# A change to a kernel

A Trainium2 kernel in raw Bass. Each change is traced through the code before it is run; then its result is given, and at the end why.

## The inputs

The reference program's inputs, by name, type and shape:

~~~text
x: float32 [625, 512]
src: int32 [20000]
dst: int32 [20000]
edge_type_8: int32 [20000]
L0_gnn_W_self: float32 [512, 512]
L0_gnn_b_self: float32 [512]
L0_gnn_W_rel: float32 [16, 512, 512]
L0_gnn_b_rel: float32 [16, 512]
L0_ffn_router_w: float32 [8, 512]
L0_ffn_router_b: float32 [8]
L0_ffn_fc1_w: float32 [8, 2048, 512]
L0_ffn_fc1_b: float32 [8, 2048]
L0_ffn_fc2_w: float32 [8, 512, 1024]
L0_ffn_fc2_b: float32 [8, 512]
~~~

## The kernel

This version passes the check below. Parts that the changes do not touch are left out, as marked.

~~~python
from contextlib import ExitStack
import concourse.bass as bass
from concourse import mybir
F32 = mybir.dt.float32
F16 = mybir.dt.float16
I32 = mybir.dt.int32
U32 = mybir.dt.uint32
ACT = mybir.ActivationFunctionType
ALU = mybir.AluOpType
AX_X = mybir.AxisListType.X
P = 128
NODES = 625
D = 512
KD = D // P
NT = (NODES + P - 1) // P
PADDED = NT * P
LAST = NODES - (NT - 1) * P
EDGES = 20000
RELS = 8
EXPERTS = 8
HID = 1024
KH = HID // P
EP = 125
EC = EDGES // EP
EDGE_CHUNKS = (EDGES + NT * (P - 1)) // P
COLS_PER_REL = EC // RELS
COLS_PER_TILE = COLS_PER_REL // NT
RING = 20
HALF = RING // 2
# ... lines 30 to 32 left out
CH = 1024
REL_CHUNKS = 2
GNN_CHUNKS = REL_CHUNKS * (2 * RELS + 1)
# ... lines 36 to 49 stand in the diff
            return ctx.enter_context(nc.sbuf_tensor(name, shape, dt))
        def sem(name):
            return ctx.enter_context(nc.semaphore(name))
        x_sb = sb("x_sb", [P, NT, D], F32)
        xT_hi = sb("xT_hi", [P, KD, PADDED], F16)
        xT_lo = sb("xT_lo", [P, KD, PADDED], F16)
        w_raw = sb("w_raw", [P, RAW, CH], F32)
        w_hi = sb("w_hi", [P, SLOTS, CH], F16)
        w_lo = sb("w_lo", [P, SLOTS, CH], F16)
# ... lines 59 to 62 left out
        def part(cols):
            cut[0] += cols
            return scratch[:, cut[0] - cols:cut[0]]
# ... lines 66 to 78 left out
        place_i = edge_part(2, I32)
        lo_i = edge_part(2, I32)
        rel_f = edge_part(1, F32)[:, 0, :]
        in_bucket = edge_part(2 * NT, F32).rearrange("p (l b) c -> p l b c", l=2)
# ... lines 83 to 94 stand in the diff
        count = sb("count", [P, NT, 2 * RELS], F32)
        b_self_row = w_lo[:, KH + 1, :].bitcast(F32)
        ident = sb("ident", [P, P], F32)
        zeros = sb("zeros", [P, D], F16)
        iota_f = sb("iota_f", [P, 176], F32)
        iota_h = sb("iota_h", [P, 176], F16)
        iota_i = sb("iota_i", [P, 176], I32)
        before = sb("before", [P, P], F32)
        ones = sb("ones", [P, EC], F32)
# ... lines 104 to 117 left out
        bank_f = sb("bank_f", [1, 2, EDGE_CHUNKS], F32)
        bank_i = sb("bank_i", [1, 2, EDGE_CHUNKS + 3], I32)
# ... lines 120 to 126 stand in the diff
        rw_raw = sb("rw_raw", [P, KD * EXPERTS], F32)
        rw_hi = sb("rw_hi", [P, KD * EXPERTS], F16)
        rw_lo = sb("rw_lo", [P, KD * EXPERTS], F16)
        rb_row = sb("rb_row", [P, EXPERTS], F32)
        logits = sb("logits", [P, NT, EXPERTS], F32)
        top = sb("top", [P, NT, 8], F32)
# ... lines 133 to 148 stand in the diff
        s_edges = sem("edges_loaded")
        s_small = sem("small_loaded")
        s_raw = [sem(f"w_raw_loaded{s}") for s in range(RAW)]
        s_const = sem("consts_ready")
        s_pool = sem("pool_chain")
# ... lines 154 to 156 left out
        s_xn = sem("xn_ready")
        s_xT = sem("xn_transposed")
        s_xhi = sem("xT_hi_ready")
        s_xlo = sem("xT_lo_ready")
        s_whi = sem("w_hi_ready")
        s_wlo = sem("w_lo_ready")
# ... lines 163 to 167 left out
        s_dec = sem("list_decoded")
# ... lines 169 to 187 left out
        s_cw = sem("cw_ready")
# ... lines 189 to 206 stand in the diff
                sp.dma_start(edge_in[0:EP, n, :], a.rearrange("(p c) -> p c", c=EC)).then_inc(s_edges, 16)
            sp.dma_start(x_sb[:, 0:NT - 1, :],
                         x[0:(NT - 1) * P, :].rearrange("(t p) d -> p t d", p=P)).then_inc(s_x, 16)
            sp.wait_ge(s_xpad, 1)
            sp.dma_start(x_sb[0:LAST - 1, NT - 1, :], x[(NT - 1) * P:NODES - 1, :]).then_inc(s_x, 16)
            sp.dma_start(x_sb[LAST - 1:LAST, NT - 1, :], x[NODES - 1:NODES, :]).then_inc(s_x, 16)
            def load_gnn(chunk, slot):
                sp.dma_start(w_raw[:, slot, :], gnn_w[bass.ds(chunk, 1), :, :].rearrange("a p c -> p (a c)"))\
                    .then_inc(s_raw[slot], 16)
# ... lines 216 to 221 stand in the diff
            sp.dma_start(b1[:, :], fc1_b).then_inc(s_small, 16)
            sp.dma_start(b2[:, :], fc2_b).then_inc(s_small, 16)
            def relation(r, q):
                sp.wait_ge(s_wlo, 2 * r + 2)
                load_gnn(2 * r + 2, 2 * (1 - q))
                load_gnn(2 * r + 3, 2 * (1 - q) + 1)
                sp.wait_ge(s_rlo, NT * (r + 1))
# ... lines 229 to 233 left out
            with sp.Fori(0, EXPERTS * SLOTS // RAW) as i:
                for s in range(RAW):
                    sp.wait_ge(s_wlo, GNN_CHUNKS - RAW + RAW * i + s + 1)
                    sp.dma_start(w_raw[:, s, :],
# ... lines 238 to 244 stand in the diff
                    sp.dma_start(out[t * P:NODES - 1, :], acc[0:LAST - 1, t, :]).then_inc(s_out, 16)
                    sp.dma_start(out[NODES - 1:NODES, :], acc[LAST - 1:LAST, t, :]).then_inc(s_out, 16)
            sp.wait_ge(s_store[0], 16 * RELS)
            sp.wait_ge(s_store[1], 16 * RELS)
            sp.wait_ge(s_out, 16 * (NT + 1))
        @block.gpsimd
        def _(pool):
            links = [0]
            def link(ins):
                links[0] += 1
                ins.then_inc(s_pool, 1)
                pool.wait_ge(s_pool, links[0])
            link(pool.memset(ident[:, :], 0.0))
            pool.affine_select(out=ident[:, :], in_=ident[:, :], compare_op=ALU.not_equal, fill=1.0, base=0,
                               pattern=[[-1, P]], channel_multiplier=1).then_inc(s_const, 1)
            link(pool.memset(before[:, :], 0.0))
            pool.affine_select(out=before[:, :], in_=before[:, :], compare_op=ALU.is_ge, fill=1.0, base=0,
                               pattern=[[-1, P]], channel_multiplier=1).then_inc(s_const, 1)
            link(pool.iota(iota_i[:, :], pattern=[[1, 176]], base=0, channel_multiplier=0))
            link(pool.tensor_copy(iota_f[:, :], iota_i[:, :]))
# ... lines 265 to 270 stand in the diff
                    .then_inc(s_gat[slot], 16)
            def gather_half(l, a, h, batch, summed):
                if summed is not None:
                    pool.wait_ge(s_seg, summed)
                    pool.sem_inc(s_idx, 1)
                at = l * EDGE_CHUNKS + RING * a + HALF * h
# ... lines 277 to 280 left out
                pool.sem_inc(s_pool, 1)
# ... lines 282 to 284 left out
            for l in range(2):
                pool.wait_ge(s_dec, l + 1)
                for q in range(2):
                    pool.wait_ge(s_store[q], 16 * (RELS // 2) * (l + 1))
                base = l * (4 * turns - 2 + 1)
# ... lines 290 to 292 left out
                first = base + 2 * (1 + l)
                with pool.Fori(1, turns) as a:
                    for h in range(2):
                        gather_half(l, a, h, 4 * a + (first - 4 + 2 * (h + 1)),
                                    RING * a + (l * EDGE_CHUNKS - RING + HALF * (h + 1)))
                if l == 1:
                    pool.wait_ge(s_seg, EDGE_CHUNKS)
                pool.tensor_copy(ring_idx[:, RING:RING + 1],
# ... lines 301 to 311 stand in the diff
                for t in range(NT):
                    act.wait_ge(s_xT, NT * n + t + 1)
# ... lines 314 to 319 stand in the diff
            act.wait_ge(s_small, 16 * 5)
            act.activation(rw_hi[:, :], rw_raw[:, :], ACT.Copy, scale=SW).then_inc(s_rwh, 1)
            def relation(r, q, i):
                for t in range(NT):
                    if t >= NT - 2:
                        slot = 2 * (1 - q) + t - (NT - 2)
# ... lines 326 to 331 left out
                    act.activation(rows_out[:, q, t, 0:D], ps[:, 5 + (q + t) % 2, :], ACT.Copy,
                                   scale=SH / (SX * SW)).then_inc(s_rhi, 1)
# ... lines 334 to 338 left out
            for t in range(NT):
# ... lines 340 to 374 stand in the diff
            def link(ins):
# ... lines 376 to 385 stand in the diff
                    if n == 0:
# ... lines 387 to 393 left out
                dve.tensor_scalar(rstd[:, :], mv[:, :, 1], LN_EPS, None, ALU.add).then_inc(s_var, 1)
                dve.wait_ge(s_std, n + 1)
                link(dve.reciprocal(rstd[:, :], std[:, :]))
# ... lines 397 to 402 stand in the diff
                    dve.wait_ge(s_xhi, NT * n + t + 1)
                    dve.scalar_tensor_tensor(
                        out=xT_lo[:, :, t * P:(t + 1) * P],
# ... lines 406 to 411 stand in the diff
                        low(t - 1)
                low(NT - 1)
            dve.memset(x_sb[96:P, NT - 1, :], 0.0).then_inc(s_xpad, 1)
            layer_norm_part(0)
            split_lo(0, 0, 1)
# ... lines 417 to 423 stand in the diff
            dve.tensor_copy(place[E, :, :], edge_l[E, :, :])
# ... lines 425 to 441 left out
            early = ps[:, 7, 0:2 * NT].rearrange("p (l b) -> p l b", l=2)
            total = ps[:, 7, 16:16 + 2 * NT].rearrange("p (l b) -> p l b", l=2)
# ... lines 444 to 486 left out
            def dest_hots(l, j, slots):
                for n, s in enumerate(slots):
                    dve.tensor_scalar(dest_hot[:, s, :], iota_h[:, 0:P], dest_f[:, l, bass.ds(j + n, 1)], None,
                                      ALU.is_equal).then_inc(s_dhot, 1)
            def relation(r, q, first, second):
                for t in range(NT):
                    if t >= NT - 2:
                        slot = 2 * (1 - q) + t - (NT - 2)
# ... lines 495 to 503 left out
                    dve.scalar_tensor_tensor(out=rows_out[:, q, t, D:2 * D], in0=ps[:, 5 + (q + t) % 2, :],
                                             scalar=SH / (SX * SW), in1=rows_out[:, q, t, 0:D],
                                             op0=ALU.mult, op1=ALU.subtract).then_inc(s_rlo, 1)
            def decode(l):
                dve.wait_ge(s_sorted, EC * (l + 1))
                node = ps[:, 7, 0:2 * EDGE_CHUNKS:2]
# ... lines 510 to 512 left out
                link(dve.tensor_scalar(part_i[:, 1, :], code_i[:, :], 8, None, ALU.logical_shift_right))
# ... lines 514 to 523 stand in the diff
                relation(2 * i, 0, False, None)
# ... lines 525 to 533 left out
            dve.wait_ge(s_seg, EDGE_CHUNKS)
# ... lines 535 to 539 left out
            dve.scalar_tensor_tensor(out=rw_lo[:, :], in0=rw_raw[:, :], scalar=SW, in1=rw_hi[:, :],
                                     op0=ALU.mult, op1=ALU.subtract).then_inc(s_rwl, 1)
# ... lines 542 to 546 left out
            with dve.Fori(0, 4) as i:
                for g in range(0, SEG, 4):
                    dve.wait_ge(s_seg, SEG * i + (EDGE_CHUNKS - SEG + g + 4))
                    dest_hots(1, SEG * i + g, range(g, g + 4))
            dest_hots(1, EDGE_CHUNKS - 1, [SEG])
            dve.wait_ge(s_seg, 2 * EDGE_CHUNKS)
            dve.tensor_scalar(count[:, :, :], ps[:, 7, COUNTS:COUNTS + 2 * RELS * NT].rearrange(
                "p (t r) -> p t r", t=NT), SH, None, ALU.mult).then_inc(s_cnt, 1)
            dve.wait_ge(s_cntt, 1)
            dve.tensor_copy(countT[:, 0:4 * P], ps[0:2 * RELS, 5, :])
            dve.tensor_copy(countT[:, 4 * P:], ps[0:2 * RELS, 6, 0:P]).then_inc(s_cntc, 1)
# ... lines 558 to 562 left out
            for t in range(NT):
                ins = dve.scalar_tensor_tensor(out=x_sb[:, t, :], in0=self_sb(t), scalar=0.0,
# ... lines 565 to 570 stand in the diff
                                               scalar=1.0 / (SX * SW), in1=rb_row[:, :],
                                               op0=ALU.mult, op1=ALU.add)
# ... lines 573 to 575 left out
            link(ins)
# ... lines 577 to 632 stand in the diff
                n = 0
# ... lines 634 to 648 left out
            pe.wait_ge(s_const, 5)
# ... lines 650 to 733 left out
            for t in range(NT):
                to = ps[0:2 * RELS, 5, t * P:(t + 1) * P] if t < 4 else ps[0:2 * RELS, 6, 0:P]
# ... lines 736 to 746 left out
            pe.wait_ge(s_dec, 2)
            for t in range(NT):
                ins = product(ps[:, 7, t * EXPERTS:(t + 1) * EXPERTS],
                              lambda k: (xT_hi[:, k, t * P:(t + 1) * P], xT_lo[:, k, t * P:(t + 1) * P]),
                              lambda k: (rw_hi[:, k * EXPERTS:(k + 1) * EXPERTS],
# ... lines 752 to 758 stand in the diff
                if t >= 3:
                    ins.then_inc(s_cwt, 1)
# ... lines 761 to 803 stand in the diff
    import concourse.bacc as bacc
    from concourse.bass_utils import run_bass_kernel_spmd
    gnn = np.concatenate([np.asarray(L0_gnn_W_rel), np.asarray(L0_gnn_W_self)[None]])
    gnn = gnn.transpose(0, 2, 1).reshape(2 * RELS + 1, 2, 2, P, D).transpose(0, 1, 3, 2, 4)
    gnn = gnn.reshape(GNN_CHUNKS, P, CH)
    fc1 = np.asarray(L0_ffn_fc1_w).reshape(EXPERTS, 2, KH, P, KD, P).transpose(0, 2, 5, 4, 1, 3)
# ... lines 810 to 828 stand in the diff
    nc = bacc.Bacc("TRN2", target_bir_lowering=False, num_devices=1)
    arrays, args = {}, []
    for name, a in named.items():
        a = np.ascontiguousarray(a)
        arrays[f"in_{name}"] = a
        args.append(nc.dram_tensor(f"in_{name}", a.shape, mybir.dt.from_np(a.dtype), kind="ExternalInput").ap())
    args.append(nc.dram_tensor("out_x", (NODES, D), F32, kind="ExternalOutput").ap())
    build(nc, *args)
    return run_bass_kernel_spmd(nc, [arrays], core_ids=[0]).results[0]["out_x"]
~~~

## The check

Each version is built for the chip and then run in the instruction-level simulator with its race detector on. The run must end, and the outputs must be finite and agree with the reference within bounds. A version can fail by a data race, a semaphore race, a deadlock, NaN or inf, wrong values, a read of memory that it has not written, or a refusal by the build. The simulator fills memory that was never written with NaN and refuses most reads of bytes that still belong to an earlier tile. The race detector takes semaphore waits and drains, with what follows from them, as order. Queue order serves between TensorE's matmuls and transposes, except in the row-tile case below; on another engine it does not order a compute instruction's write after an earlier compute instruction's read, whatever the distance. It also counts as data races, when nothing orders them, two engines on one PSUM bank and 32-partition quadrant, reads included; two matmuls from different row tiles of one tiling mode into one bank and quadrant; and two Pool instructions in which different Q7 cores both read or both write the same 16 partitions, the cores being counted from each operand's start partition. A wait on an engine's compute instruction covers its earlier compute instructions. Most reads of SBUF or PSUM bytes last written under another tensor's name are refused, padding included.

## Change 1, to the kernel above

~~~diff
--- before.py
+++ after.py
@@ -36,14 +36,12 @@
 SLOTS = 12
 COUNTS = 400
 RAW = 4
-TOK = 313
+PASSES = (2 * NODES + EXPERTS * P) // P
 SX = 64.0
 SW = 64.0
 SH = 64.0
 SA = 16.0
 LN_EPS = 1e-5
-def fc1_order(j):
-    return 2 * j + 1 if j < 4 else 4 + j
 def build(nc, x, src, dst, rel, gnn_w, b_self, b_rel, router_w, router_b, ffn_w, fc1_b, fc2_b, out):
     with ExitStack() as ctx:
         def sb(name, shape, dt):
@@ -83,12 +81,23 @@
         running = edge_part(2 * NT, F32).rearrange("p (l b) c -> p l b c", l=2)
         assert cut[0] <= 2 * NT * 1024 + (RING + 1) * 1024
         cut[0] = 0
-        aT_hi = part(KH * PADDED).rearrange("p (k n) -> p k n", n=PADDED)
-        aT_lo = part(KH * PADDED).rearrange("p (k n) -> p k n", n=PADDED)
+        w_hi2 = part(SLOTS * CH).rearrange("p (s c) -> p s c", s=SLOTS)
+        w_lo2 = part(SLOTS * CH).rearrange("p (s c) -> p s c", s=SLOTS)
+        wset = ((w_hi, w_lo), (w_hi2, w_lo2))
+        xr_hi = part(NT * D).rearrange("p (t n) -> p t n", t=NT)
+        xr_lo = part(NT * D).rearrange("p (t n) -> p t n", t=NT)
+        slot_hot = part(NT * P).rearrange("p (t n) -> p t n", t=NT)
+        xg_hi = part(KD * P).rearrange("p (k n) -> p k n", k=KD)
+        xg_lo = part(KD * P).rearrange("p (k n) -> p k n", k=KD)
+        aT_hi = part(KH * P).rearrange("p (k n) -> p k n", k=KH)
+        aT_lo = part(KH * P).rearrange("p (k n) -> p k n", k=KH)
+        silu = part(2 * KH * P).bitcast(F32).rearrange("p (k n) -> p k n", k=KH)
+        glu = part(2 * KH * P).bitcast(F32).rearrange("p (k n) -> p k n", k=KH)
         acc = part(2 * NT * D).bitcast(F32).rearrange("p (t n) -> p t n", t=NT)
-        silu = part(2 * 2 * 320).bitcast(F32).rearrange("p (c n) -> p c n", c=2)
-        glu = part(2 * 2 * 320).bitcast(F32).rearrange("p (c n) -> p c n", c=2)
+        y_sb = part(2 * D).bitcast(F32)
         cwT = part(2 * PADDED).bitcast(F32)[0:EXPERTS, :]
+        in_pass = part(2 * NT * EXPERTS * NT).bitcast(F32)\
+            .rearrange("p (c e t) -> p c e t", c=NT, e=EXPERTS)
         xn = sb("xn", [P, 2, D], F32)
         b_rel_sb = sb("b_rel_sb", [2 * RELS, D], F32)
         rel_hot = sb("rel_hot", [P, 2, EDGE_CHUNKS, RELS], F16)
@@ -120,7 +129,6 @@
         code_i = sb("code_i", [P, EDGE_CHUNKS], I32)
         part_i = sb("part_i", [P, 2, EDGE_CHUNKS], I32)
         dest_f = sb("dest_f", [P, 2, EDGE_CHUNKS], F32)
-        row_f = sb("row_f", [P, EDGE_CHUNKS], F32)
         row_rel = sb("row_rel", [P, EDGE_CHUNKS], F32)
         row_idx = sb("row_idx", [P, 2, EDGE_CHUNKS], U32)
         ring_idx = sb("ring_idx", [P, RING + 1], U32)
@@ -133,16 +141,29 @@
         top_i = sb("top_i", [P, NT, 8], U32)
         top_if = sb("top_if", [P, NT, 8], F32)
         soft = sb("soft", [P, 4, NT], F32)
-        cw_a = sb("cw_a", [P, EXPERTS, NT], F32)
-        cw_b = sb("cw_b", [P, EXPERTS, NT], F32)
+        valid = sb("valid", [P, NT], F32)
+        hot1 = sb("hot1", [P, NT, EXPERTS], F32)
+        hot2 = sb("hot2", [P, NT, EXPERTS], F32)
+        mask = sb("mask", [P, NT, EXPERTS], F32)
+        cum = sb("cum", [P, NT, EXPERTS], F32)
+        pos = sb("pos", [P, NT, EXPERTS], F32)
+        cw_a = sb("cw_a", [P, NT, EXPERTS], F32)
         cw = sb("cw", [P, NT, EXPERTS], F32)
-        cw_s = sb("cw_s", [P, EXPERTS * NT], F32)
+        np_f = sb("np_f", [P, EXPERTS], F32)
+        np_i = sb("np_i", [P, EXPERTS], I32)
+        end_f = sb("end_f", [P, EXPERTS], F32)
+        first_f = sb("first_f", [P, EXPERTS], F32)
+        base_i = sb("base_i", [1, EXPERTS], I32)
+        count_i = sb("count_i", [1, EXPERTS], I32)
+        y_row = sb("y_row", [P, 2, NT], F32)
+        y_idx = sb("y_idx", [P, 2, NT], U32)
         b1 = sb("b1", [P, EXPERTS * 2 * KH], F32)
         b1_s = sb("b1_s", [P, EXPERTS * 2 * KH], F32)
         b2 = sb("b2", [EXPERTS, D], F32)
         ps = ctx.enter_context(nc.psum_tensor("ps", [P, 8, 512], F32))
         ps_flat = ps[:, :, :].rearrange("p b n -> p (b n)")
         rows_dram = nc.dram_tensor("rows_dram", [2 * RELS * PADDED, 2 * D], F16, kind="Internal").ap()
+        y_dram = nc.dram_tensor("y_dram", [(PASSES + NT - 1) * P, D], F32, kind="Internal").ap()
         rows_by_rel = rows_dram.rearrange("(r t p) c -> p r t c", p=P, t=NT)
         s_x = sem("x_loaded")
         s_xpad = sem("x_pad_zeroed")
@@ -189,18 +210,51 @@
         s_cwt = sem("cw_transposed")
         s_cwc = sem("cwT_copied")
         s_b2 = sem("bias2_summed")
-        s_fc1 = sem("fc1_done")
+        s_acc = sem("acc_started")
+        s_cum = sem("expert_counts_ready")
+        s_epre = sem("expert_prefix_done")
+        s_plan = sem("passes_planned")
+        s_xrh = sem("xr_hi_ready")
+        s_xrl = sem("xr_lo_ready")
+        s_slot = sem("slot_hot_ready")
+        s_disp = sem("tokens_brought")
+        s_xgh = sem("xg_hi_ready")
+        s_xgl = sem("xg_lo_ready")
+        s_fc1 = sem("fc1_group_done")
         s_silu = sem("silu_ready")
-        s_turn = sem("silu_turn")
-        s_free1 = sem("fc1_pair_free")
+        s_glu = sem("glu_ready")
         s_ahi = sem("a_hi_ready")
         s_alo = sem("a_lo_ready")
         s_fc2 = sem("fc2_done")
-        s_comb = sem("combined")
+        s_y = sem("y_ready")
+        s_yst = sem("y_stored")
+        s_yfree = sem("y_free")
+        s_turn = sem("turn")
+        s_yzero = sem("y_dram_zeroed")
+        s_ygat = [sem(f"y_gathered{t}") for t in range(NT)]
+        s_done = sem("tile_done")
+        s_half = sem("first_row_added")
         s_rwh = sem("router_hi_ready")
         s_rwl = sem("router_lo_ready")
         s_out = sem("out_stored")
         block = ctx.enter_context(nc.Block())
+        def pairs(eng, expert):
+            with eng.Fori(0, EXPERTS // 2 - 1) as i:
+                expert(2 * i, 0, False)
+                expert(2 * i + 1, 1, False)
+            expert(EXPERTS - 2, 0, False)
+            expert(EXPERTS - 1, 1, True)
+        def plan_of(kind, e):
+            (_, (first,)), (_, (count,)) = (nc.values_load_multi_w_load_instructions(
+                table[0:1, bass.ds(e, 1)], engines=[kind], min_val=low, max_val=high)
+                for table, low, high in ((base_i, 0, PASSES - 1), (count_i, 1, NT)))
+            return first, count
+        def passes(eng, kind, e, do):
+            first, count = plan_of(kind, e)
+            do(e, 0, first, True)
+            with eng.Fori(1, NT) as c:
+                with eng.If(count > c):
+                    do(e, c, first + c, False)
         @block.sync
         def _(sp):
             for n, a in enumerate((src, dst, rel)):
@@ -216,6 +270,11 @@
             load_gnn(0, 0)
             load_gnn(1, 1)
             sp.dma_start(b_rel_sb[:, :], b_rel).then_inc(s_brel, 16)
+            sp.wait_ge(s_const, 4)
+            for n in range(2):
+                sp.dma_start(y_dram[0:PASSES * P, :].rearrange("(t p) c -> p t c", p=P)[:, :, n * D // 2:(n + 1) * D // 2],
+                             zeros[:, :].bitcast(F32).rearrange("p (a c) -> p a c", a=1)
+                             .to_broadcast([P, PASSES, D // 2])).then_inc(s_yzero, 16)
             sp.dma_start(b_self_row[:, :], b_self.to_broadcast([P, D])).then_inc(s_small, 16)
             sp.dma_start(rw_raw[:, :], router_w).then_inc(s_small, 16)
             sp.dma_start(rb_row[:, :], router_b.to_broadcast([P, EXPERTS])).then_inc(s_small, 16)
@@ -238,7 +297,7 @@
                                  ffn_w[bass.ds(RAW * i + s, 1), :, :].rearrange("a p c -> p (a c)"))\
                         .then_inc(s_raw[s], 16)
             for t in range(NT):
-                sp.wait_ge(s_comb, NT * EXPERTS + t + 1)
+                sp.wait_ge(s_done, t + 1)
                 if t < NT - 1:
                     sp.dma_start(out[t * P:(t + 1) * P, :], acc[:, t, :]).then_inc(s_out, 16)
                 else:
@@ -265,6 +324,9 @@
             pool.tensor_copy(iota_h[:, :], iota_f[:, :]).then_inc(s_const, 1)
             pool.memset(zeros[:, :], 0.0).then_inc(s_const, 1)
             pool.memset(ones[:, :], 1.0).then_inc(s_const, 1)
+            link(pool.memset(valid[:, :], 1.0))
+            pool.affine_select(out=valid[:, :], in_=valid[:, :], compare_op=ALU.is_ge, fill=0.0, base=NODES - 1,
+                               pattern=[[-P, NT]], channel_multiplier=-1).then_inc(s_const, 1)
             def gather(l, slot):
                 pool.indirect_dma_start(gathered[:, slot, :], None, rows_dram[0:(l + 1) * RELS * PADDED, :],
                                         bass.IndirectOffsetOnAxis(ap=ring_idx[:, slot:slot + 1], axis=0))\
@@ -301,11 +363,30 @@
                                  row_idx[:, l, EDGE_CHUNKS - 1:EDGE_CHUNKS]).then_inc(s_idx, 1)
                 pool.wait_ge(s_idx, first + 4 * (turns - 1) + 1)
                 gather(l, RING)
+            pool.wait_ge(s_yzero, 32)
+            pool.wait_ge(s_plan, 1)
+            pool.sem_inc(s_yfree, 1)
+            def store(e, c, q, main):
+                pool.wait_ge(s_y, q + 2)
+                pool.sem_inc(s_pool, 1)
+                pool.dma_start(y_dram[bass.ds(q * P, P), :], y_sb).then_inc(s_yst, 16)
+                pool.wait_ge(s_yst, 16 * q + 16)
+                pool.sem_inc(s_yfree, 1)
+            with pool.Fori(0, EXPERTS) as e:
+                passes(pool, mybir.EngineType.Pool, e, store)
+            pool.wait_ge(s_wlo, GNN_CHUNKS + EXPERTS * SLOTS)
+            for t in range(NT):
+                for n in range(2):
+                    if t == RAW and n == 0:
+                        pool.wait_ge(s_done, 1)
+                    pool.indirect_dma_start(w_raw[:, t % RAW, n * D:(n + 1) * D], None, y_dram[0:PASSES * P, :],
+                                            bass.IndirectOffsetOnAxis(ap=y_idx[:, n, t:t + 1], axis=0))\
+                        .then_inc(s_ygat[t], 16)
         @block.scalar
         def _(act):
-            def split_hi(slot, raw, loaded):
+            def split_hi(slot, raw, loaded, to=w_hi):
                 act.wait_ge(s_raw[raw], loaded)
-                act.activation(w_hi[:, slot, :], w_raw[:, raw, :], ACT.Copy, scale=SW).then_inc(s_whi, 1)
+                act.activation(to[:, slot, :], w_raw[:, raw, :], ACT.Copy, scale=SW).then_inc(s_whi, 1)
             def layer_norm_part(n):
                 act.wait_ge(s_var, n + 1)
                 act.activation(std[:, :], rstd[:, :], ACT.Sqrt).then_inc(s_std, 1)
@@ -314,6 +395,8 @@
                     act.activation(xT_hi[:, :, t * P:(t + 1) * P],
                                    ps[:, 5 + t % 2, :].rearrange("p (k m) -> p k m", k=KD),
                                    ACT.Copy, scale=SX).then_inc(s_xhi, 1)
+                    if n == 1:
+                        act.activation(xr_hi[:, t, :], xn[:, t % 2, :], ACT.Copy, scale=SX).then_inc(s_xrh, 1)
             layer_norm_part(0)
             split_hi(0, 0, 16)
             split_hi(1, 1, 16)
@@ -340,35 +423,43 @@
                 act.wait_ge(s_tr, 2 * RELS * NT + t + 1)
                 act.activation(self_sb(t), ps[:, 5 + t % 2, :], ACT.Copy, scale=1.0 / (SX * SW))\
                     .then_inc(s_self, 1)
-            def split_ffn(slot, n):
-                raw = n[1]
-                used = GNN_CHUNKS // RAW + (1 if raw < GNN_CHUNKS % RAW else 0)
-                split_hi(slot, raw, 16 * (n[0] + used + 1))
+            def split_ffn(e, n, parity):
+                used = GNN_CHUNKS // RAW + (1 if n % RAW < GNN_CHUNKS % RAW else 0)
+                split_hi(n, n % RAW, 48 * e + 16 * (n // RAW + used + 1), wset[parity][0])
             for j in range(KH):
-                split_ffn(j, (j // RAW, j % RAW))
+                split_ffn(0, j, 0)
             layer_norm_part(1)
+            for j in range(KH, SLOTS):
+                split_ffn(0, j, 0)
             act.wait_ge(s_dif, 1)
             act.activation(soft[:, 1, :], soft[:, 0, :], ACT.Exp).then_inc(s_exp, 1)
-            def expert(e, last):
-                for j in range(KH):
-                    for c in range(2):
-                        act.wait_ge(s_fc1, 16 * e + 2 * j + c + 1)
+            act.wait_ge(s_plan, 1)
+            act.sem_inc(s_y, 1)
+            def expert(e, parity, last):
+                def one(e, c, q, main):
+                    split = main and not last
+                    act.wait_ge(s_disp, q + 2)
+                    act.activation(xg_hi[:, :, :], ps[:, 0, :].rearrange("p (k n) -> p k n", k=KD), ACT.Copy)\
+                        .then_inc(s_xgh, 1)
+                    for g in range(2):
+                        for n in range(4 * g, 4 * g + 4 if split else 0):
+                            split_ffn(e + 1, n, 1 - parity)
+                        act.wait_ge(s_fc1, 2 * q + g + 1)
                         act.sem_inc(s_turn, 1)
-                        act.activation(silu[:, c, 0:TOK], ps[:, 2 * c, 0:TOK], ACT.Silu,
-                                       bias=b1[:, bass.ds(2 * KH * e + j, 1)], scale=1.0 / (SX * SW))\
-                            .then_inc(s_silu, 1)
-                        act.wait_ge(s_free1, 16 * e + 2 * j + c + 3)
-                        act.activation(aT_hi[:, j, c * TOK:(c + 1) * TOK], glu[:, c, 0:TOK], ACT.Copy,
+                        for j in range(4 * g, 4 * g + 4):
+                            act.activation(silu[:, j, :], ps[:, 2 + 2 * g, (j % 4) * P:(j % 4 + 1) * P], ACT.Silu,
+                                           bias=b1[:, bass.ds(2 * KH * e + j, 1)], scale=1.0 / (SX * SW))\
+                                .then_inc(s_silu, 1)
+                        act.wait_ge(s_glu, 2 * q + g + 1)
+                        act.activation(aT_hi[:, 4 * g:4 * g + 4, :], glu[:, 4 * g:4 * g + 4, :], ACT.Copy,
                                        scale=SA / (SX * SW)).then_inc(s_ahi, 1)
-                    if j < 4:
-                        n = KH + (j if last else 2 * j)
-                        split_ffn(KH + j, (3 * e + n // RAW, n % RAW))
-                    if not last:
-                        n = KH + fc1_order(j)
-                        split_ffn(j, (3 * e + n // RAW, n % RAW))
-            with act.Fori(0, EXPERTS - 1) as e:
-                expert(e, False)
-            last_expert(expert)
+                    for n in range(KH, SLOTS if split else 0):
+                        split_ffn(e + 1, n, 1 - parity)
+                    act.wait_ge(s_yfree, q + 1)
+                    act.wait_ge(s_fc2, q + 1)
+                    act.activation(y_sb, ps[:, 6, :], ACT.Copy, scale=1.0 / (SA * SW)).then_inc(s_y, 1)
+                passes(act, mybir.EngineType.Activation, e, one)
+            pairs(act, expert)
         @block.vector
         def _(dve):
             links = [0]
@@ -376,10 +467,10 @@
                 links[0] += 1
                 ins.then_inc(s_dve, 1)
                 dve.wait_ge(s_dve, links[0])
-            def split_lo(slot, raw, hi_count):
+            def split_lo(slot, raw, hi_count, hi=w_hi, lo=w_lo):
                 dve.wait_ge(s_whi, hi_count)
-                dve.scalar_tensor_tensor(out=w_lo[:, slot, :], in0=w_raw[:, raw, :], scalar=SW,
-                                         in1=w_hi[:, slot, :], op0=ALU.mult, op1=ALU.subtract)\
+                dve.scalar_tensor_tensor(out=lo[:, slot, :], in0=w_raw[:, raw, :], scalar=SW,
+                                         in1=hi[:, slot, :], op0=ALU.mult, op1=ALU.subtract)\
                     .then_inc(s_wlo, 1)
             def layer_norm_part(n):
                 for t in range(NT):
@@ -397,6 +488,8 @@
                 def normalise(t):
                     if t >= 2:
                         dve.wait_ge(s_xT, NT * n + t - 1)
+                        if n == 1:
+                            dve.wait_ge(s_xrl, t - 1)
                     dve.tensor_scalar(xn[:, t % 2, :], x_sb[:, t, :], mv[:, t, 0:1], rstd[:, t:t + 1],
                                       ALU.subtract, ALU.mult).then_inc(s_xn, 1)
                 def low(t):
@@ -406,6 +499,11 @@
                         in0=ps[:, 5 + t % 2, :].rearrange("p (k m) -> p k m", k=KD), scalar=SX,
                         in1=xT_hi[:, :, t * P:(t + 1) * P], op0=ALU.mult, op1=ALU.subtract)\
                         .then_inc(s_xlo, 1)
+                    if n == 1:
+                        dve.wait_ge(s_xrh, t + 1)
+                        dve.scalar_tensor_tensor(out=xr_lo[:, t, :], in0=xn[:, t % 2, :], scalar=SX,
+                                                 in1=xr_hi[:, t, :], op0=ALU.mult, op1=ALU.subtract)\
+                            .then_inc(s_xrl, 1)
                 for t in range(NT):
                     normalise(t)
                     if t >= 1:
@@ -417,7 +515,7 @@
             split_lo(1, 1, 2)
             E = slice(0, EP)
             dve.wait_ge(s_edges, 48)
-            dve.wait_ge(s_const, 5)
+            dve.wait_ge(s_const, 6)
             dve.tensor_scalar(edge_t[E, :, :], edge_in[E, 0:2, :], 7, None, ALU.logical_shift_right)
             link(dve.tensor_scalar(edge_l[E, :, :], edge_in[E, 0:2, :], P - 1, None, ALU.bitwise_and))
             dve.tensor_copy(tile_f[E, :, :], edge_t[E, :, :])
@@ -514,10 +612,10 @@
                 dve.tensor_scalar(dest_f[:, l, :], part_i[:, 0, :], -1.0, None, ALU.add)
                 link(dve.tensor_scalar(row_rel[:, :], part_i[:, 1, :], float(PADDED), float(l * RELS * PADDED),
                                        ALU.mult, ALU.add))
-                link(dve.tensor_tensor(row_f[:, :], node, row_rel[:, :], ALU.add))
+                link(dve.tensor_tensor(row_rel[:, :], node, row_rel[:, :], ALU.add))
                 for v in range(RELS):
                     dve.tensor_scalar(rel_hot[:, l, :, v], part_i[:, 1, :], float(v), None, ALU.is_equal)
-                dve.tensor_copy(row_idx[:, l, :], row_f[:, :]).then_inc(s_dec, 1)
+                dve.tensor_copy(row_idx[:, l, :], row_rel[:, :]).then_inc(s_dec, 1)
             relation(0, 0, True, None)
             relation(1, 1, False, None)
             with dve.Fori(1, RELS // 2) as i:
@@ -565,6 +663,8 @@
                                                in1=x_sb[:, t, :], op0=ALU.max, op1=ALU.add)
             link(ins)
             layer_norm_part(1)
+            for j in range(KH, SLOTS):
+                split_lo(j, j % RAW, GNN_CHUNKS + j + 1)
             dve.wait_ge(s_lg, 1)
             for t in range(NT):
                 ins = dve.scalar_tensor_tensor(out=logits[:, t, :], in0=ps[:, 7, t * EXPERTS:(t + 1) * EXPERTS],
@@ -577,56 +677,110 @@
             for t in range(NT):
                 ins = dve.max_index(top_i[:, t, :], top[:, t, :], logits[:, t, :])
             dve.tensor_tensor(soft[:, 0, :], top[:, :, 1], top[:, :, 0], ALU.subtract).then_inc(s_dif, 1)
-            link(ins) if False else None
+            link(ins)
+            link(dve.tensor_copy(top_if[:, :, :], top_i[:, :, :]))
+            for e in range(EXPERTS):
+                dve.scalar_tensor_tensor(out=hot1[:, :, e], in0=top_if[:, :, 0], scalar=float(e),
+                                         in1=valid[:, :], op0=ALU.is_equal, op1=ALU.mult)
+                ins = dve.scalar_tensor_tensor(out=hot2[:, :, e], in0=top_if[:, :, 1], scalar=float(e),
+                                               in1=valid[:, :], op0=ALU.is_equal, op1=ALU.mult)
+            link(ins)
+            link(dve.tensor_tensor(mask[:, :, :], hot1[:, :, :], hot2[:, :, :], ALU.add))
+            link(dve.tensor_copy(cum[:, 0, :], mask[:, 0, :]))
+            for t in range(1, NT):
+                link(dve.tensor_tensor(cum[:, t, :], cum[:, t - 1, :], mask[:, t, :], ALU.add))
+            dve.sem_inc(s_cum, 1)
             dve.wait_ge(s_exp, 1)
-            link(dve.tensor_copy(top_if[:, :, :], top_i[:, :, :]))
             link(dve.tensor_scalar(soft[:, 0, :], soft[:, 1, :], 1.0, None, ALU.add))
             link(dve.reciprocal(soft[:, 2, :], soft[:, 0, :]))
             link(dve.tensor_tensor(soft[:, 3, :], soft[:, 1, :], soft[:, 2, :], ALU.mult))
-            for e in range(EXPERTS):
-                dve.scalar_tensor_tensor(out=cw_a[:, e, :], in0=top_if[:, :, 0], scalar=float(e),
-                                         in1=soft[:, 2, :], op0=ALU.is_equal, op1=ALU.mult)
-                ins = dve.scalar_tensor_tensor(out=cw_b[:, e, :], in0=top_if[:, :, 1], scalar=float(e),
-                                               in1=soft[:, 3, :], op0=ALU.is_equal, op1=ALU.mult)
-            link(ins)
-            link(dve.tensor_tensor(cw[:, :, :].rearrange("p t e -> p e t"), cw_a[:, :, :], cw_b[:, :, :], ALU.add))
-            dve.tensor_scalar(cw_s[:, :].rearrange("p (e t) -> p e t", t=NT),
-                              cw[:, :, :].rearrange("p t e -> p e t"), 1.0 / (SA * SW), None, ALU.mult)\
-                .then_inc(s_cw, 1)
-            dve.memset(aT_hi[:, :, 2 * TOK:PADDED], 0.0).then_inc(s_free1, 1)
-            dve.memset(aT_lo[:, :, 2 * TOK:PADDED], 0.0).then_inc(s_free1, 1)
+            def by_tile(a):
+                return a.rearrange("p (t a) -> p t a", a=1).to_broadcast([P, NT, EXPERTS])
+            def by_expert(a):
+                return a.rearrange("p (a e) -> p a e", a=1).to_broadcast([P, NT, EXPERTS])
+            dve.tensor_tensor(cw_a[:, :, :], hot1[:, :, :], by_tile(soft[:, 2, :]), ALU.mult)
+            link(dve.tensor_tensor(cw[:, :, :], hot2[:, :, :], by_tile(soft[:, 3, :]), ALU.mult))
+            dve.tensor_tensor(cw[:, :, :], cw[:, :, :], cw_a[:, :, :], ALU.add).then_inc(s_cw, 1)
+            dve.wait_ge(s_epre, 1)
+            early = ps[:, 7, 0:EXPERTS]
+            total = ps[:, 7, 16:16 + EXPERTS]
+            link(dve.tensor_scalar(np_f[:, :], total, float(P - 1), None, ALU.add))
+            link(dve.tensor_copy(np_i[:, :], np_f[:, :]))
+            link(dve.tensor_scalar(np_i[:, :], np_i[:, :], 7, None, ALU.logical_shift_right))
+            link(dve.tensor_copy(end_f[:, :], np_i[:, :]))
+            link(dve.tensor_scalar(np_f[:, :], end_f[:, :], 1.0, None, ALU.max))
+            link(dve.tensor_tensor_scan(end_f[:, :], ones[:, 0:EXPERTS], np_f[:, :], 0.0, ALU.mult, ALU.add))
+            dve.tensor_copy(count_i[:, :], np_f[0:1, :])
+            link(dve.tensor_tensor(first_f[:, :], end_f[:, :], np_f[:, :], ALU.subtract))
+            dve.tensor_copy(base_i[:, :], first_f[0:1, :])
+            link(dve.tensor_tensor(pos[:, :, :], cum[:, :, :], mask[:, :, :], ALU.subtract))
+            link(dve.tensor_tensor(pos[:, :, :], pos[:, :, :], by_expert(early), ALU.add))
+            link(dve.scalar_tensor_tensor(out=cum[:, :, :], in0=pos[:, :, :], scalar=1.0, in1=mask[:, :, :],
+                                          op0=ALU.add, op1=ALU.mult))
+            for c in range(NT):
+                ins = dve.tensor_scalar(in_pass[:, c, :, :], cum[:, :, :].rearrange("p t e -> p e t"),
+                                        -1.0 - P * c, None, ALU.add)
+            link(ins)
+            dve.sem_inc(s_plan, 1)
+            def rows_of_tokens():
+                link(dve.tensor_scalar(np_f[:, :], first_f[:, :], float(P), None, ALU.mult))
+                link(dve.tensor_tensor(pos[:, :, :], pos[:, :, :], by_expert(np_f[:, :]), ALU.add))
+                link(dve.tensor_tensor(hot1[:, :, :], hot1[:, :, :], pos[:, :, :], ALU.mult))
+                link(dve.tensor_tensor(hot2[:, :, :], hot2[:, :, :], pos[:, :, :], ALU.mult))
+                dve.tensor_reduce(y_row[:, 0, :], hot1[:, :, :], AX_X, ALU.add)
+                link(dve.tensor_reduce(y_row[:, 1, :], hot2[:, :, :], AX_X, ALU.add))
+                link(dve.tensor_copy(y_idx[:, :, :], y_row[:, :, :]))
+            def expert(e, parity, last):
+                def one(e, c, q, main):
+                    split = main and not last
+                    dve.wait_ge(s_disp, q + 1)
+                    for t in range(NT):
+                        at = NT * EXPERTS * c + NT * e + t
+                        ins = dve.tensor_scalar(
+                            slot_hot[:, t, :], iota_h[:, 0:P],
+                            in_pass[:, :, :, :].rearrange("p c e t -> p (c e t)")[:, bass.ds(at, 1)], None,
+                            ALU.is_equal)
+                    ins.then_inc(s_slot, 1)
+                    dve.wait_ge(s_disp, q + 2)
+                    dve.tensor_copy(xg_lo[:, :, :], ps[:, 1, :].rearrange("p (k n) -> p k n", k=KD))\
+                        .then_inc(s_xgl, 1)
+                    for g in range(2):
+                        for n in range(4 * g, 4 * g + 4 if split else 0):
+                            split_next(e, n, parity)
+                        for j in range(4 * g, 4 * g + 4):
+                            dve.wait_ge(s_silu, KH * q + j + 1)
+                            ins = dve.scalar_tensor_tensor(
+                                out=glu[:, j, :], in0=ps[:, 3 + 2 * g, (j % 4) * P:(j % 4 + 1) * P],
+                                scalar=b1_s[:, bass.ds(2 * KH * e + KH + j, 1)], in1=silu[:, j, :],
+                                op0=ALU.add, op1=ALU.mult)
+                        ins.then_inc(s_glu, 1)
+                        dve.wait_ge(s_ahi, 2 * q + g + 1)
+                        dve.scalar_tensor_tensor(out=aT_lo[:, 4 * g:4 * g + 4, :], in0=glu[:, 4 * g:4 * g + 4, :],
+                                                 scalar=SA / (SX * SW), in1=aT_hi[:, 4 * g:4 * g + 4, :],
+                                                 op0=ALU.mult, op1=ALU.subtract).then_inc(s_alo, 1)
+                    for n in range(KH, SLOTS if split else 0):
+                        split_next(e, n, parity)
+                passes(dve, mybir.EngineType.DVE, e, one)
+            def split_next(e, n, parity):
+                split_lo(n, n % RAW, SLOTS * e + (GNN_CHUNKS + SLOTS + n + 1), *wset[1 - parity])
             dve.wait_ge(s_cwt, 2)
             dve.tensor_copy(cwT[:, 0:4 * P], ps[0:EXPERTS, 6, :])
             dve.tensor_copy(cwT[:, 4 * P:], ps[0:EXPERTS, 7, 128:256]).then_inc(s_cwc, 1)
+            rows_of_tokens()
             for t in range(NT):
                 dve.wait_ge(s_b2, t + 1)
-                dve.tensor_tensor(acc[:, t, :], ps[:, 4 + t % 4, :], x_sb[:, t, :], ALU.add).then_inc(s_comb, 1)
-            def expert(e, last):
-                for j in range(KH):
-                    for c in range(2):
-                        dve.wait_ge(s_silu, 16 * e + 2 * j + c + 1)
-                        dve.scalar_tensor_tensor(out=glu[:, c, 0:TOK], in0=ps[:, 2 * c + 1, 0:TOK],
-                                                 scalar=b1_s[:, bass.ds(2 * KH * e + KH + j, 1)],
-                                                 in1=silu[:, c, 0:TOK], op0=ALU.add, op1=ALU.mult)\
-                            .then_inc(s_free1, 1)
-                        dve.wait_ge(s_ahi, 16 * e + 2 * j + c + 1)
-                        dve.scalar_tensor_tensor(out=aT_lo[:, j, c * TOK:(c + 1) * TOK], in0=glu[:, c, 0:TOK],
-                                                 scalar=SA / (SX * SW), in1=aT_hi[:, j, c * TOK:(c + 1) * TOK],
-                                                 op0=ALU.mult, op1=ALU.subtract).then_inc(s_alo, 1)
-                    if j < 4:
-                        n = KH + (j if last else 2 * j)
-                        split_lo(KH + j, n % RAW, GNN_CHUNKS + SLOTS * e + n + 1)
-                    if not last:
-                        n = KH + fc1_order(j)
-                        split_lo(j, n % RAW, GNN_CHUNKS + SLOTS * e + n + 1)
-                for t in range(NT):
-                    dve.wait_ge(s_fc2, NT * e + t + 1)
-                    dve.scalar_tensor_tensor(out=acc[:, t, :], in0=ps[:, 4 + t % 4, :],
-                                             scalar=cw_s[:, bass.ds(NT * e + t, 1)], in1=acc[:, t, :],
-                                             op0=ALU.mult, op1=ALU.add).then_inc(s_comb, 1)
-            with dve.Fori(0, EXPERTS - 1) as e:
-                expert(e, False)
-            last_expert(expert)
+                dve.tensor_tensor(acc[:, t, :], ps[:, 2 + t % 4, :], x_sb[:, t, :], ALU.add).then_inc(s_acc, 1)
+            pairs(dve, expert)
+            for t in range(NT):
+                dve.wait_ge(s_ygat[t], 32)
+                for n in range(2):
+                    ins = dve.scalar_tensor_tensor(out=acc[:, t, :], in0=w_raw[:, t % RAW, n * D:(n + 1) * D],
+                                                   scalar=soft[:, 2 + n, t:t + 1], in1=acc[:, t, :],
+                                                   op0=ALU.mult, op1=ALU.add)
+                    if n == 0:
+                        ins.then_inc(s_half, 1)
+                        dve.wait_ge(s_half, t + 1)
+                ins.then_inc(s_done, 1)
         @block.tensor
         def _(pe):
             def product(to, lhs, rhs, terms, skip=False):
@@ -752,7 +906,12 @@
                                          rw_lo[:, k * EXPERTS:(k + 1) * EXPERTS]),
                               range(KD))
             ins.then_inc(s_lg, 1)
+            pe.wait_ge(s_cum, 1)
+            pe.matmul(ps[:, 7, 0:EXPERTS], before[:, :], cum[:, NT - 1, :], start=True, stop=True)
+            pe.matmul(ps[:, 7, 16:16 + EXPERTS], ones[:, 0:P], cum[:, NT - 1, :], start=True, stop=True)\
+                .then_inc(s_epre, 1)
             pe.wait_ge(s_cw, 1)
+            pe.wait_ge(s_plan, 1)
             for t in range(NT):
                 to = ps[0:EXPERTS, 6, t * P:(t + 1) * P] if t < 4 else ps[0:EXPERTS, 7, 128:256]
                 ins = pe.transpose(to, cw[:, t, :], ident[:, :])
@@ -761,43 +920,50 @@
             pe.wait_ge(s_cwc, 1)
             for t in range(NT):
                 if t == 4:
-                    pe.wait_ge(s_comb, 1)
-                pe.matmul(ps[:, 4 + t % 4, :], cwT[:, t * P:(t + 1) * P], b2[:, :], start=True, stop=True)\
+                    pe.wait_ge(s_acc, 1)
+                pe.matmul(ps[:, 2 + t % 4, :], cwT[:, t * P:(t + 1) * P], b2[:, :], start=True, stop=True)\
                     .then_inc(s_b2, 1)
-            pe.wait_ge(s_wlo, GNN_CHUNKS + KH)
-            def expert(e, last):
-                for j in range(KH):
-                    n = fc1_order(j) - (SLOTS - KH)
-                    pe.wait_ge(s_wlo, SLOTS * e + (GNN_CHUNKS + n + 1))
-                    for c in range(2):
-                        pe.wait_ge(s_free1, 16 * e + 2 * j + c + 1)
+            pe.wait_ge(s_xrl, NT)
+            pe.wait_ge(s_acc, NT)
+            pe.sem_inc(s_disp, 1)
+            def expert(e, parity):
+                wh, wl = wset[parity]
+                def one(e, c, q, main):
+                    pe.wait_ge(s_slot, q + 1)
+                    for n, rows in enumerate((xr_hi, xr_lo)):
+                        for k in range(KD):
+                            for t in range(NT):
+                                ins = pe.matmul(ps[:, n, k * P:(k + 1) * P], rows[:, t, k * P:(k + 1) * P],
+                                                slot_hot[:, t, :], start=(t == 0), stop=(t == NT - 1))
+                    ins.then_inc(s_disp, 1)
+                    pe.wait_ge(s_xgh, q + 1)
+                    pe.wait_ge(s_xgl, q + 1)
+                    for j in range(KH):
+                        if main:
+                            pe.wait_ge(s_wlo, SLOTS * e + (GNN_CHUNKS + j + 1))
                         for half_at in range(2):
                             ins = product(
-                                ps[:, 2 * c + half_at, 0:TOK],
-                                lambda k: (w_hi[:, j, (2 * k + half_at) * P:(2 * k + half_at + 1) * P],
-                                           w_lo[:, j, (2 * k + half_at) * P:(2 * k + half_at + 1) * P]),
-                                lambda k: (xT_hi[:, k, c * TOK:(c + 1) * TOK], xT_lo[:, k, c * TOK:(c + 1) * TOK]),
-                                range(KD))
-                        ins.then_inc(s_fc1, 1)
-                for t in range(NT):
-                    pe.wait_ge(s_comb, NT * e + (5, 2, 3, 4, 6)[t])
-                    m = 0
+                                ps[:, 2 + 2 * (j // 4) + half_at, (j % 4) * P:(j % 4 + 1) * P],
+                                lambda k: tuple(w[:, j, (2 * k + half_at) * P:(2 * k + half_at + 1) * P]
+                                                for w in (wh, wl)),
+                                lambda k: (xg_hi[:, k, :], xg_lo[:, k, :]), range(KD))
+                        if j % 4 == 3:
+                            ins.then_inc(s_fc1, 1)
+                    pe.wait_ge(s_y, q + 1)
                     for k in range(KH):
-                        if t == 0:
-                            pe.wait_ge(s_alo, 16 * e + 2 * k + 2)
-                            if k % 2 == 0:
-                                pe.wait_ge(s_wlo, SLOTS * e + (GNN_CHUNKS + KH + (k // 2 if last else k) + 1))
-                        a_h, a_l = (a[:, k, t * P:(t + 1) * P] for a in (aT_hi, aT_lo))
-                        b_h, b_l = (b[:, KH + k // 2, (k % 2) * D:(k % 2 + 1) * D] for b in (w_hi, w_lo))
-                        for a, b in ((a_h, b_h), (a_h, b_l), (a_l, b_h)):
-                            ins = pe.matmul(ps[:, 4 + t % 4, :], a, b, start=(m == 0), stop=(m == 3 * KH - 1))
-                            m += 1
+                        if k % 4 == 0:
+                            pe.wait_ge(s_alo, 2 * q + k // 4 + 1)
+                        if main and k % 2 == 0:
+                            pe.wait_ge(s_wlo, SLOTS * e + (GNN_CHUNKS + KH + k // 2 + 1))
+                        w_h, w_l = (w[:, KH + k // 2, (k % 2) * D:(k % 2 + 1) * D] for w in (wh, wl))
+                        for n, (a, b) in enumerate(((aT_hi, w_h), (aT_hi, w_l), (aT_lo, w_h))):
+                            ins = pe.matmul(ps[:, 6, :], a[:, k, :], b, start=(k == 0 and n == 0),
+                                            stop=(k == KH - 1 and n == 2))
                     ins.then_inc(s_fc2, 1)
-            with pe.Fori(0, EXPERTS - 1) as e:
-                expert(e, False)
-            last_expert(expert)
-def last_expert(expert):
-    expert(EXPERTS - 1, True)
+                passes(pe, mybir.EngineType.PE, e, one)
+            with pe.Fori(0, EXPERTS // 2) as i:
+                expert(2 * i, 0)
+                expert(2 * i + 1, 1)
 def kernel(x, src, dst, edge_type_8, L0_gnn_W_self, L0_gnn_b_self, L0_gnn_W_rel, L0_gnn_b_rel,
            L0_ffn_router_w, L0_ffn_router_b, L0_ffn_fc1_w, L0_ffn_fc1_b, L0_ffn_fc2_w, L0_ffn_fc2_b):
     import numpy as np
@@ -810,19 +976,12 @@
     fc1 = fc1.reshape(EXPERTS, KH, P, CH)
     fc2 = np.asarray(L0_ffn_fc2_w).transpose(0, 2, 1).reshape(EXPERTS, 4, 2, P, D).transpose(0, 1, 3, 2, 4)
     fc2 = fc2.reshape(EXPERTS, 4, P, CH)
-    stream = [fc1[0, j] for j in range(KH)]
-    for e in range(EXPERTS):
-        for j in range(KH):
-            if j < 4:
-                stream.append(fc2[e, j])
-            if e + 1 < EXPERTS:
-                stream.append(fc1[e + 1, j])
     named = {
         "x": x, "src": src, "dst": dst, "rel": edge_type_8, "gnn_w": gnn,
         "b_self": np.asarray(L0_gnn_b_self)[None], "b_rel": L0_gnn_b_rel,
         "router_w": np.asarray(L0_ffn_router_w).reshape(EXPERTS, KD, P).transpose(2, 1, 0).reshape(P, KD * EXPERTS),
         "router_b": np.asarray(L0_ffn_router_b)[None],
-        "ffn_w": np.stack(stream),
+        "ffn_w": np.concatenate([fc1, fc2], axis=1).reshape(EXPERTS * SLOTS, P, CH),
         "fc1_b": np.asarray(L0_ffn_fc1_b).reshape(EXPERTS * 2 * KH, P).transpose(1, 0),
         "fc2_b": L0_ffn_fc2_b,
     }
~~~

### Trace

1. Hunks in order:
- `TOK` and `fc1_order` go; `PASSES` = (1250+1024)//128 = 17.
- Scratch overlay: second weight set `w_hi2`/`w_lo2`, `xr_*`, `slot_hot`, `xg_*`, one-pass `aT_*`, `silu`, `glu`, `acc`, `y_sb`, `cwT`, `in_pass`.
- `row_f` goes; planning tensors and `y_dram` of (17+4)*128 rows are new.
- Semaphores, `pairs`, `plan_of`, `passes`.
- sync: zeroes `y_dram`; output waits on `s_done`.
- Pool: `valid`, y stores, final gathers into `w_raw`.
- Scalar and vector: `xr` in layer norm 1, splits one expert ahead, per-pass work; vector also plans.
- Tensor: prefix matmuls, dispatch in banks 0/1, fc1 in 2 to 5, fc2 in 6.
- Host: `ffn_w` becomes fc1 then fc2 for each expert.

2. Can passes exceed 17? Each expert takes max(1, ceil(n/128)), at most (n+128)/128, so the sum is at most 2274/128, hence 17. `base_i` is at most 16 and `count_i` at most ceil(625/128) = 5 = NT, inside both load bounds. The address range of `q*P` reaches 20*128, and `y_dram` has 21 blocks. Closed.

3. Is the plan right? `before[p,j]` is filled with 1 where p-j<0, so its matmul counts tokens on earlier partitions. `pos = cum - mask + early` adds earlier tiles on the same partition, giving unique positions. `valid` keeps 624-p-128t >= 0, which is 625 tokens. The scan of `np_f` with ones gives inclusive ends; subtracting `np_f` gives first passes, so `q` runs 0,1,2,... across experts without gaps. `in_pass` is indexed (c,e,t) by `NT*EXPERTS*c + NT*e + t`. An unmasked token gives -1-128c and never matches the iota. Correct.

4. Are the in-place vector operations ordered? In the planning, each dependent step has `link`. `count_i` and `base_i` copies are unlinked, but the next linked instruction covers them, before `dve.sem_inc(s_plan, 1)`. `link(ins)` after the soft subtraction refers to the last `max_index`, which is what `top_i` needs. `rows_of_tokens` overwrites `np_f`, `pos` and `hot1` after linked readers. The reuse of `row_rel` is linked before `row_idx` reads it, and the next decode has links before rewriting it. Closed.

5. Bank 7: logits are read and linked before `s_cum`; the prefix matmuls follow. The vector reads `early` and `total` after `s_epre`. The cw transposes wait on `s_plan`, after those reads. Both prefix matmuls are single-matmul groups; the Trainium skill's PSUM page says the start flag clears bits, not data, so the first result survives the second. Closed.

6. `xn` reuse in layer norm 1: `normalise(2)` waits `s_xT` 6 and `s_xrl` 1. `low(0)` was issued after `normalise(1)`, and its xr part waits on `s_xrh`, so the scalar read is covered too. No cycle. `xr_hi` is written after `s_xT`, hence after the linked x update and the segment work before it.

7. Expert 0 weights: chunks 0..7 split, then layer norm, then 8..11 on both engines. Vector counts are 34+j+1 = 43..46. `b_self_row` lives in `w_lo` slot 9. Its reader is in a part left out; the slot is written only after `link(ins)` on the x result. Loads: chunk n waits `s_wlo` 30+n+1, so chunk 12 needs 43, which is chunk 8 consumed. For i=0 the threshold is low against GNN chunks 32 and 33, but this wait is unchanged, lines just before it are left out, and the order of these first loads is unaltered.

8. Splits ahead, e=0: `split_ffn(1,0,1)` waits raw 0 for 48+16*(0+9+1) = 208; nine GNN loads, three expert-0 loads and the new one make 13*16 = 208. Raw 2 needs 48+16*9 = 192 = 12*16, also right. Vector waits `s_whi` 34+12+1 = 47. Does the load stream stall? Chunks 4..7 of e+1 need chunks 0..3 low-split; the vector does those before waiting on `s_silu`, and the scalar does its four before waiting on `s_fc1`. The other set was last read by expert e-1; both engines have passed `s_disp` q+2, whose matmul follows those reads in tensor order. For e=7 tensor waits reach 34+84+12 = 130, the total produced. Closed.

9. A first pass, q=0: tensor increments `s_disp` to 1; vector makes `slot_hot`; dispatch raises it to 2; scalar reads bank 0 and vector bank 1. Tensor waits on both, writes banks 2/3, signals, then 4/5. Scalar reads bank 2 with vector on 3, then 4 with 5, both only after the four groups ended. fc2 waits `s_y` 1 and both `s_alo` values. Scalar waits `s_yfree` 1 and `s_fc2` 1, then raises `s_y` to 2; Pool stores.

10. A middle pass, q=6: `slot_hot` is rewritten at `s_disp` 7, after dispatch 5. Rewriting `xg_*` waits for dispatch 6, behind fc1 of pass 5. `aT_hi` was protected by `s_fc2` 6; `aT_lo` by `s_disp` 8. The vector's own read of `glu` reaches its rewrite through `s_alo`, tensor, `s_disp`. Banks 2 to 5 are safe since fc2 of pass 5 waited on both `s_alo`. Bank 6 waits `s_y` 7. `y_sb` waits `s_yfree` 7, given after store 5 reached its full count. With q=16, `s_yst` reaches 272. In the last pass of each expert nothing waits for a further pass: `If(count > c)` sees the same table on all four engines.

11. Do all four engines read the plan after it exists? Pool, scalar and tensor wait `s_plan`; vector wrote it itself behind a link. The build's handling of the register loads cannot be seen.

12. `y_dram`: both zeroing halves cover 256 columns, matching `zeros` viewed as F32, after `s_const` 4, which follows the zeros memset. Pool waits `s_yzero` 32 before storing. Padding tokens gather row 0, finite. Gathers wait `s_wlo` 130, so both split engines are done with `w_raw`; `y_idx` was linked before that. Tile 4 reuses slot 0 after `s_done` 1. The second accumulation waits `s_half`. Closed.

13. Bias sums: banks 2+t%4, tile 4 waits `s_acc` 1; experts wait `s_acc` NT, ordering bank 2 reuse and the later reads of `acc`. Transposed cw gives `s_cwt` 2 as waited.

14. Scratch now needs 45328 F16 columns: 24576 weights, 5120 xr, 640+1024+2048 per-pass operands, 4096 silu/glu, 5120 acc, 1024+1280+400. Its declared size is in lines 59 to 62, left out, so no total can be formed. This is the main residual risk. Operands are legal: one-hot matmul operands are F16 on both sides, prefix operands F32, and no vector instruction has two PSUM inputs.

15. No printed line yields a fault. The riskiest access is the split writing the alternate weight set in scratch while tensor runs; `act.wait_ge(s_disp, q + 2)` and its vector twin close it. The forecast is a pass, with scratch space and builder acceptance unseen.

Verdict before the run: it passes the check (chance of passing: 76 in 100).

### Result

The version passed the check.

## Why change 1 passed

A near version failed with a data race:

~~~text
RaceCondition: Single-core race (core 0)
WRITE(xn) without proper synchronization with prior op READ(xn) which is DVE instruction #1241, but this WRITE is only synchronized with DVE instructions through #1238.
Prior Instruction I-3761 : DVE TensorScalarPtr wait:S[xr_hi_ready]>=1 out=[dt.float16@scratch_set+27136:[[46112, 128], [1, 512]]] in=[dt.float32@xn_set:[[1024, 128], [1, 512]], 64, dt.float16@scratch_set+24576:[[46112, 128], [1, 512]]] op0=AluOpType.mult reverse0=False op1=AluOpType.subtract reverse1=False apply_transpose=False is_tensor_scalar_addr=False is_scalar_tensor_tensor=True is_tensor_tensor_scan=False negate_second_output=False  update:S[xr_lo_ready]++1
[cut]
~~~

From that version to this one:

~~~diff
--- before.py
+++ after.py
@@ -489,4 +489,6 @@
                     if t >= 2:
                         dve.wait_ge(s_xT, NT * n + t - 1)
+                        if n == 1:
+                            dve.wait_ge(s_xrl, t - 1)
                     dve.tensor_scalar(xn[:, t % 2, :], x_sb[:, t, :], mv[:, t, 0:1], rstd[:, t:t + 1],
                                       ALU.subtract, ALU.mult).then_inc(s_xn, 1)
~~~

The easiest place to break is the two-slot buffer `xn[:, t % 2, :]` in the second layer norm. The change adds two readers of it: the scalar copy into `xr_hi`, and the vector instruction writing `xr_lo`. For tile 2, `dve.wait_ge(s_xT, NT * n + t - 1)` waits for 6, five increments from the first layer norm plus tile 0's transposition. That covers `normalise(0)` and the tensor read, not the later vector read. The line that keeps it right is `dve.wait_ge(s_xrl, t - 1)`, which waits for 1. Because the `xr_lo` instruction first waits `s_xrh` for `t + 1`, its completion also covers the scalar read.

The near version lacks only that wait. Its message names the reader, DVE #1241 (I-3761): it waits `xr_hi_ready` for 1, updates `xr_lo_ready` and writes scratch offset 27136, which is 24576 + 5*512, the start of `xr_lo`. The writer is not printed; it is likely `normalise(2)`. Being ordered only through #1238 fits, likely, `normalise(0)`, with `normalise(1)`, the `xT_lo` write and the `xr_lo` write after it.

The deciding rule comes from the stated check and the message: vector queue order does not order a write after an earlier read. With n = 0 there is no `xr` read, so no such wait is needed. Chip behaviour: not run.

The trace in hindsight. The forecast was right. Step 6 decided it: "`normalise(2)` waits `s_xT` 6 and `s_xrl` 1", with the scalar read covered through `s_xrh`. Step 15 ranked the alternate weight set as riskiest, while the near run points to `xn`. Step 14's open doubt closes: its 45328 columns recount correctly, and the message prints a scratch row of 46112 F16 elements, so 784 remain. The pass also settles for the checker the builder's acceptance and the register loads left open in step 11. Step 7 rested on left-out lines for the first expert loads and the `b_self_row` reader; the passing run found no fault there.

To carry over. When a change adds a same-engine reader to a rotating buffer, check that the next overwrite of that slot waits on that reader's own completion, since a wait made for an older reader may cover only earlier instructions.
